# A change to a kernel

A Trainium2 kernel in raw Bass for eight cores. Each change is traced through the code before it is run; then its result is given, and at the end why.

## The inputs

The reference program's inputs, by name, type and shape, before any split over the cores:

~~~text
L0_attn_x: float32 [4, 4096, 1024]
L0_attn_wq: float32 [1024, 1024]
L0_attn_wk: float32 [256, 1024]
L0_attn_wv: float32 [256, 1024]
L0_attn_wo: float32 [1024, 1024]
L0_attn_q_norm_w: float32 [64]
L0_attn_k_norm_w: float32 [64]
L0_ffn_W_r: float32 [1024, 1024]
L0_ffn_W_k: float32 [1024, 1024]
L0_ffn_W_v: float32 [1024, 1024]
L0_ffn_mu_r: float32 [1024]
L0_ffn_mu_k: float32 [1024]
~~~

## The kernel

This version passes the check below. Parts that the changes do not touch are left out, as marked.

~~~python
import numpy as np
import concourse.bass as bass
import concourse.mybir as mybir
from concourse.bass_utils import run_bass_kernel_spmd
F32 = mybir.dt.float32
AF = mybir.ActivationFunctionType
ALU = mybir.AluOpType
D = 1024
NCH = 8
NH = 16
HD = 64
B, L = 4, 4096
CORE_T = 2048
HALO = 16
TILE = 512
NT = CORE_T // TILE
TT = TILE + HALO
BLOCKS = [(0, 112), (112, 112), (224, 112), (336, 112), (448, 64)]
NSTEP = 2 * len(BLOCKS)
NU = 11
NLOAD = 22
NEG = -1e30
SHIFT = 8.0
def _consts():
    c = {}
    sl = np.array([2.0 ** (-0.5 * (h + 1)) for h in range(NH)], dtype=np.float64)
    m = np.full((128, 2, 2, 4, 112), NEG, dtype=np.float64)
    for i in range(112):
        for j in range(i, i + 17):
            for pair in range(2):
                for par in range(2):
                    for r in range(4):
                        m[j, pair, par, r, i] = sl[2 * pair + par + 4 * r] * (j - i - 16) - SHIFT
    c["mask"] = m.astype(np.float32).reshape(128, 1792)
    p = np.arange(128)
    c["blk"] = ((p[:, None] // 64) == (p[None, :] // 64)).astype(np.float32) / 64.0
    selq = np.zeros((128, 64), dtype=np.float32)
    selqt = np.zeros((128, 256), dtype=np.float32)
    for par in range(2):
        for half in range(2):
            selq[64 * half:64 * half + 64, 32 * par + 2 * par + half] = 1.0 / 64.0
            for j in range(4):
                selqt[32 * j + 2 * par + half, 128 * par + 64 * half:128 * par + 64 * half + 64] = 1.0
    c["selq"], c["selqt"] = selq, selqt
    return c
QA11, QA12, QA22, QS3, QS1, QS2, QS4 = range(7)
KQ, QM, QL, F0, F1, R0, R1, O0, O1, W0, W1 = range(NU)
XN, XK, XR, AT, KA = range(5)
PROD = [XN, XN, XN, XK, XK, XR, XR, AT, AT, KA, KA]
LOADS = [[0, 1], [2, 3], [4], [6, 7], [8, 9], [10, 11], [12, 13], [14, 15], [16, 17], [18, 19], [20, 21]]
VLOAD = 5
def build_program():
    nc = bass.Bass("TRN2", target_bir_lowering=False, dynamic_dma_scratch_size=1024)
    xin = nc.dram_tensor("xin", [D, CORE_T + HALO], F32, kind="ExternalInput").ap()
    yout = nc.dram_tensor("yout", [D, CORE_T], F32, kind="ExternalOutput").ap()
    w_all = nc.dram_tensor("w_all", [NLOAD * 128, 2048], F32, kind="ExternalInput").ap()
    c_mask = nc.dram_tensor("c_mask", [128, 1792], F32, kind="ExternalInput").ap()
    c_blk = nc.dram_tensor("c_blk", [128, 128], F32, kind="ExternalInput").ap()
    c_selq = nc.dram_tensor("c_selq", [128, 64], F32, kind="ExternalInput").ap()
    c_selqt = nc.dram_tensor("c_selqt", [128, 256], F32, kind="ExternalInput").ap()
    c_vec = nc.dram_tensor("c_vec", [128, 32], F32, kind="ExternalInput").ap()
    sb = lambda name, shape: nc.alloc_sbuf_tensor(name, shape, F32).ap()
    pm = lambda name, shape: nc.alloc_psum_tensor(name, shape, F32).ap()
# ... lines 64 to 72 left out
    u2buf = sb("u2buf", [128, 512])
    u3buf = sb("u3buf", [128, 512])
    kbuf = sb("kbuf", [128, 2 * TT])
    vbuf = sb("vbuf", [128, 5 * 256])
    pbuf = sb("pbuf", [128, 2 * 1024])
    rden = sb("rden", [128, 448])
    ksq = sb("ksq", [128, 2 * TILE])
    khs = sb("khs", [128, 2 * HALO])
    bhd = sb("bhd", [128, 4 * HALO])
    qstd = sb("qstd", [128, TILE])
    sumx = sb("sumx", [128, TT])
    sumsq = sb("sumsq", [128, TT])
    lna = sb("lna", [128, TT])
    lnb = sb("lnb", [128, TT])
    mask = sb("mask", [128, 1792])
    blk = sb("blk", [128, 128])
    selq = sb("selq", [128, 64])
    selqt = sb("selqt", [128, 256])
    vec = sb("vec", [128, 32])
    onesd = sb("onesd", [128, 128])
    ones64 = sb("ones64", [128, 64])
    psS = pm("psS", [128, 1024])
    psN = pm("psN", [128, 512])
    psO = pm("psO", [128, 512])
    psD = [pm("psD0", [128, 512]), pm("psD1", [128, 512]), pm("psD2", [128, 512]), pm("psD3", [128, 512])]
    SCALE, EPS_LN, EPS_RMS, ZERO, FIRST = (vec[:, i:i + 1] for i in range(5))
    QNW, KNW = vec[:, 5:6], vec[:, 6:7]
    MUR = [vec[:, 8 + i:9 + i] for i in range(NCH)]
    MUK = [vec[:, 16 + i:17 + i] for i in range(NCH)]
    v3 = lambda ap, n: ap.rearrange("p (c t) -> p c t", t=n)
    ch = lambda buf, ci: buf[:, TILE * ci: TILE * ci + TILE]
    xnc = lambda ci, lo, n: xn[:, TT * ci + lo: TT * ci + lo + n]
    xn3, xry3, xkr3, kact3, qbuf3 = v3(xn, TT), v3(xry, TILE), v3(xkr, TILE), v3(kact, TILE), v3(qbuf, TILE)
    kbuf3, ct3, mask4 = v3(kbuf, TT), v3(pbuf, TILE), v3(mask, 448)
    RAW = {XN: xn3[:, :, HALO:TT], XK: xkr3, XR: xry3, AT: qbuf3, KA: kact3}
    def tparts(tt, prod):
        t4 = tbufs[(5 * tt + prod) % 2].rearrange("p (k c t) -> p k c t", k=4, c=4)
        t3 = t4[:, 2] if prod == XN else RAW[prod][:, 0:4, 256:512]
        return t4[:, 0], t4[:, 1], t3, t4[:, 3]
    sqparts = [kact, tbufs[1]]
    def quarter(j, row, col):
        tok = slice(256 * col, 256 * col + 256)
        if j == KQ:
            ktok = slice(HALO + 256 * col, HALO + 256 * col + 256)
            return [(0, 256, kbuf3[:, row:row + 1, ktok]), (256, 512, qbuf3[:, 4 * row:4 * row + 1, tok])]
        if j == QM:
            return [(0, 512, qbuf3[:, 4 * row + 1:4 * row + 3, tok])]
        if j == QL:
            return [(0, 256, qbuf3[:, 4 * row + 3:4 * row + 4, tok])]
        if j in (F0, F1):
            return [(0, 512, kact3[:, 4 * row + 2 * (j - F0):4 * row + 2 * (j - F0) + 2, tok])]
        if j in (R0, R1):
            return [(0, 512, xkr3[:, 4 * row + 2 * (j - R0):4 * row + 2 * (j - R0) + 2, tok])]
        return [(0, 512, ct3[:, 2 * row:2 * row + 2, tok])]
    width = lambda j: 256 * len(LOADS[j])
    sem = lambda name: nc.semaphore(name).__enter__()
    s_const, s_vec, s_init, s_x = sem("const"), sem("vec"), sem("init"), sem("x")
    s_x0 = [[sem("x0h%dc%d" % (h, i)) for i in range(NCH)] for h in range(2)]
    s_wa, s_sumx = sem("wa"), sem("sumx")
    s_w = [sem("w0"), sem("w1"), sem("w2"), sem("w3")]
    s_s12, s_s34 = sem("s12"), sem("s34")
    s_free = [sem("free%d" % i) for i in range(4)]
    s_p1, s_p6, s_p2, s_p7, s_p4, s_p3 = (sem(n) for n in ("p1", "p6", "p2", "p7", "p4", "p3"))
    s_p1c, s_u2, s_u3, s_c22, s_c11 = (sem(n) for n in ("p1c", "u2", "u3", "c22", "c11"))
    s_t = sem("tparts")
    s_xsq, s_sums, s_stat = sem("xsq"), sem("sums"), sem("stat")
    s_msq, s_var, s_std, s_xn = sem("msq"), sem("var"), sem("std"), sem("xn")
    s_lnsq, s_lnadd = sem("lnsq"), sem("lnadd")
    s_ksq, s_kss, s_kstd, s_kn = sem("ksq"), sem("kss"), sem("kstd"), sem("kn")
    s_bhd, s_kh, s_khsq, s_khss, s_khstd = sem("bhd"), sem("kh"), sem("khsq"), sem("khss"), sem("khstd")
    s_qsq, s_qss, s_qstd, s_qrec = sem("qsq"), sem("qss"), sem("qstd"), sem("qrec")
    s_bc, s_bco, s_qn = sem("bc"), sem("bco"), sem("qn")
    s_vmm, s_v, s_halo, s_xk, s_xr = sem("vmm"), sem("v"), sem("halo"), sem("xk"), sem("xr")
    s_s, s_mask, s_exp, s_pv, s_att = sem("s"), sem("mask"), sem("exp"), sem("pv"), sem("att")
    s_kact, s_r = sem("kact"), sem("r")
    s_xres, s_post, s_y = sem("xres"), sem("post"), sem("y")
    PARTS = [(0, HALO + 256), (HALO + 256, 256)]
    PART_PS = [(psS[:, 0:HALO + 256], psS[:, 512:768 + HALO]), (psN[:, 0:256], psO[:, 0:256])]
    order = []
    for tt in range(NT):
        for j in range(NU):
            order += [("G1", tt, j), ("G2", tt, j), ("G3", tt, j)]
            if j == QL:
                order += [("V", tt, g) for g in range(5)] + [("BC", tt, c) for c in (0, 2, 4, 6)]
    BANK = {job: (i % 4, i // 4) for i, job in enumerate(order)}
    def sync_program(e):
        def load_w(tt, pos):
            n = NLOAD * tt + pos
            dst = wslots[n % 4][:, 0:2048]
            e.dma_start(out=dst, in_=w_all[128 * pos:128 * pos + 128, :]).then_inc(s_w[n % 4], 16)
        xin3 = xin.rearrange("(c p) t -> p c t", p=128)
        yout3 = yout.rearrange("(c p) t -> p c t", p=128)
        for h, (lo, n) in enumerate(PARTS):
            for ci in range(NCH):
# ... lines 167 to 179 left out
        for tt in range(NT):
# ... lines 181 to 232 left out
    def tensor_program(e):
        def bank(job):
            b, n = BANK[job]
            if n > 0:
                e.wait_ge(s_free[b], n)
            return psD[b]
        def product(tt, j, group, quad, rhs, first):
            ps = psD[BANK[group, tt, j][0]]
            for i, pos in enumerate(LOADS[j]):
                slot = wslots[(NLOAD * tt + pos) % 4]
                for c in range(4):
                    mm = e.matmul(ps[:, 256 * i:256 * i + 256],
                                  slot[:, 512 * quad + 128 * c:512 * quad + 128 * c + 128], rhs[:, c, :],
                                  start=(first and i == 0 and c == 0), stop=(c == 3), skip_group_check=True)
            return mm
        def front(tt, j):
            prod = PROD[j]
            bank(("G1", tt, j))
            if tt == 0 and j == KQ:
                e.wait_ge(s_wa, 32)
            else:
                for pos in LOADS[j]:
                    n = NLOAD * tt + pos
                    e.wait_ge(s_w[n % 4], 16 * (n // 4 + 1))
            if j == KQ:
                e.wait_ge(s_xn, 2 * tt + 1)
            elif j == F0:
                e.wait_ge(s_xk, tt + 1)
            elif j == R0:
                e.wait_ge(s_xr, tt + 1)
            elif j == O0:
                e.wait_ge(s_att, NSTEP * tt + NSTEP)
            elif j == W0:
                e.wait_ge(s_kact, 4 * tt + 4)
            product(tt, j, "G1", QA11, RAW[prod][:, 0:4, 0:256], True).then_inc(s_p1, 1)
        def weighed(tt, j):
            return (NLOAD - 1) * tt + LOADS[j][-1] + (1 if j <= QL else 0)
        def p6(tt, j):
            t = 4 * (5 * tt + PROD[j])
            bank(("G2", tt, j))
            e.wait_ge(s_s12, weighed(tt, j))
            e.wait_ge(s_t, t + 2)
            product(tt, j, "G2", QS2, tparts(tt, PROD[j])[1], True).then_inc(s_p6, 1)
        def p5(tt, j):
            bank(("G3", tt, j))
            product(tt, j, "G3", QS1, tparts(tt, PROD[j])[0], True)
        def p2(tt, j):
            if j == KQ:
                e.wait_ge(s_xn, 2 * tt + 2)
            e.wait_ge(s_p1c, NU * tt + j + 1)
            product(tt, j, "G1", QA12, RAW[PROD[j]][:, 4:8, 0:256], False).then_inc(s_p2, 1)
        def p7(tt, j):
            e.wait_ge(s_u2, NU * tt + j + 1)
            e.wait_ge(s_t, 4 * (5 * tt + PROD[j]) + 3)
            e.wait_ge(s_s34, weighed(tt, j))
            product(tt, j, "G2", QS3, tparts(tt, PROD[j])[2], False).then_inc(s_p7, 1)
        def p4(tt, j):
            e.wait_ge(s_u3, NU * tt + j + 1)
            e.wait_ge(s_t, 4 * (5 * tt + PROD[j]) + 4)
            product(tt, j, "G2", QA22, tparts(tt, PROD[j])[3], False).then_inc(s_p4, 1)
        def p3(tt, j):
            e.wait_ge(s_c22, NU * tt + j + 1)
            product(tt, j, "G3", QS4, RAW[PROD[j]][:, 4:8, 256:512], False).then_inc(s_p3, 1)
        def values_mm(tt, g):
            qoff, qlen = BLOCKS[g]
            ps = bank(("V", tt, g))
            n = NLOAD * tt + VLOAD
            wv = wslots[n % 4]
            if g == 0:
                e.wait_ge(s_w[n % 4], 16 * (n // 4 + 1))
            for ci in range(NCH):
                mm = e.matmul(ps[0:qlen + HALO, 0:256], xnc(ci, qoff, qlen + HALO),
                              wv[:, 256 * ci:256 * ci + 256], start=(ci == 0), stop=(ci == NCH - 1))
            mm.then_inc(s_vmm, 1)
        def scores(tt, st):
            qoff, qlen = BLOCKS[st // 2]
            kw, pair = qlen + HALO, st % 2
            if st == 0:
                e.wait_ge(s_qn, 8 * tt + 8)
                e.wait_ge(s_kn, tt + 1)
            if tt + st > 0:
                e.wait_ge(s_mask, NSTEP * tt + st)
            for par in range(2):
                q4 = qbuf3[64 * par:64 * par + 64, pair:8:2, qoff:qoff + qlen]
                mm = e.matmul(psS[0:kw, 512 * par:512 * par + 4 * qlen],
                              kbuf[64 * par:64 * par + 64, TT * pair + qoff:TT * pair + qoff + kw],
                              q4, start=True, stop=True)
            mm.then_inc(s_s, 1)
        def weigh(tt, st):
            qoff, qlen = BLOCKS[st // 2]
            kw, pair = qlen + HALO, st % 2
            e.wait_ge(s_exp, NSTEP * tt + st + 1)
            if st == 0:
                e.wait_ge(s_v, tt + 1)
            if tt + st > 0:
                e.wait_ge(s_att, NSTEP * tt + st)
            for par in range(2):
                p4 = pbuf[0:kw, 1024 * (st % 2) + 448 * par:1024 * (st % 2) + 448 * par + 4 * qlen]
                e.matmul(psN[64 * par:64 * par + 64, 0:4 * qlen],
                         vbuf[0:kw, 256 * (st // 2) + 128 * pair + 64 * par:256 * (st // 2) + 128 * pair + 64 * par + 64],
                         p4, start=True, stop=True)
            for par in range(2):
                p4 = pbuf[0:kw, 1024 * (st % 2) + 448 * par:1024 * (st % 2) + 448 * par + 4 * qlen]
                mm = e.matmul(psO[64 * par:64 * par + 64, 0:4 * qlen], ones64[0:kw, :],
                              p4, start=True, stop=True)
            mm.then_inc(s_pv, 1)
        def attend(tt, st):
            if st + 1 < NSTEP:
                scores(tt, st + 1)
            weigh(tt, st)
        e.wait_ge(s_init, 1)
        for h, (lo, n) in enumerate(PARTS):
            for ci in range(NCH):
                e.wait_ge(s_xsq, NCH * h + ci + 1)
                e.matmul(PART_PS[h][1], onesd[:, :], sqparts[h][:, n * ci:n * ci + n],
                         start=(ci == 0), stop=(ci == NCH - 1))
            e.wait_ge(s_sumx, h + 1)
            e.matmul(PART_PS[h][0], onesd[:, :], sumx[:, lo:lo + n], start=True, stop=True).then_inc(s_stat, 1)
        front(0, KQ)
        for tt in range(NT):
            if tt == 0:
                p2(tt, KQ)
                slot = wslots[0]
                e.wait_ge(s_bhd, 1)
                for i, (quad, rhs) in enumerate(((QA11, xn3[:, 0:4, 0:HALO]), (QA12, xn3[:, 4:8, 0:HALO]))):
                    for c in range(4):
                        e.matmul(psN[:, 0:HALO], slot[:, 512 * quad + 128 * c:512 * quad + 128 * c + 128],
                                 rhs[:, c, :], start=(i == 0 and c == 0), stop=(i == 1 and c == 3))
                e.wait_ge(s_s12, 1)
                for i, (quad, rhs) in enumerate(((QS1, xn3[:, 0:4, 0:HALO]), (QA22, v3(bhd, HALO)))):
                    for c in range(4):
                        mm = e.matmul(psO[:, 0:HALO], slot[:, 512 * quad + 128 * c:512 * quad + 128 * c + 128],
                                      rhs[:, c, :], start=(i == 0 and c == 0), stop=(i == 1 and c == 3))
                mm.then_inc(s_kh, 1)
            p6(tt, KQ)
            p5(tt, KQ)
# ... lines 369 to 371 left out
            front(tt, QM)
            p4(tt, KQ)
            p3(tt, KQ)
            if tt == 0:
# ... lines 376 to 378 left out
            for ko in range(2):
                e.wait_ge(s_ksq, tt + 1)
                e.matmul(psS[:, 512 * ko:512 * ko + 512], blk[:, :], ch(ksq, ko),
                         start=True, stop=True).then_inc(s_kss, 1)
            if tt == 0:
                e.wait_ge(s_khsq, 1)
                e.matmul(psN[:, 0:2 * HALO], blk[:, :], khs[:, :], start=True, stop=True).then_inc(s_khss, 1)
            p2(tt, QM)
            p7(tt, QM)
            front(tt, QL)
            p4(tt, QM)
            p3(tt, QM)
            p6(tt, QL)
# ... lines 392 to 394 left out
            values_mm(tt, 0)
            p4(tt, QL)
            p3(tt, QL)
            values_mm(tt, 1)
            e.wait_ge(s_qsq, 3 * tt + 3)
            if tt == 0:
                e.wait_ge(s_khstd, 1)
            for par in range(2):
                for i in range(4):
                    mm = e.matmul(psN[32 * i:32 * i + 32, :], selq[:, 32 * par:32 * par + 32],
                                  ch(kact, 2 * i + par), start=(par == 0), stop=(par == 1))
            mm.then_inc(s_qss, 1)
            for g in range(2, 5):
                values_mm(tt, g)
            e.wait_ge(s_qrec, tt + 1)
            for i in range(4):
                ps = bank(("BC", tt, 2 * i))
                e.matmul(ps[:, :], selqt[32 * i:32 * i + 32, 0:128], qstd[32 * i:32 * i + 32, :],
                         start=True, stop=True).then_inc(s_bc, 1)
            e.wait_ge(s_kstd, tt + 1)
            for i in range(4):
                ps = [psS[:, 0:512], psS[:, 512:1024], psN[:, :], psO[:, :]][i]
                e.matmul(ps, selqt[32 * i:32 * i + 32, 128:256], qstd[32 * i:32 * i + 32, :],
                         start=True, stop=True).then_inc(s_bco, 1)
            front(tt, F0)
            p6(tt, F0)
# ... lines 421 to 426 left out
            attend(tt, 1)
            p4(tt, F0)
            p3(tt, F0)
            attend(tt, 2)
# ... lines 431 to 436 left out
            front(tt, R0)
            p4(tt, F1)
            attend(tt, 5)
            p3(tt, F1)
# ... lines 441 to 447 left out
            attend(tt, 8)
            p4(tt, R0)
            p3(tt, R0)
            attend(tt, 9)
# ... lines 452 to 455 left out
            front(tt, O0)
            p4(tt, R1)
            p3(tt, R1)
            p6(tt, O0)
# ... lines 460 to 463 left out
            if tt + 1 < NT:
                e.wait_ge(s_sums, tt + 1)
                e.matmul(psN[:, :], onesd[:, :], sumx[:, HALO:TT], start=True, stop=True)
                e.matmul(psO[:, :], onesd[:, :], sumsq[:, HALO:TT], start=True, stop=True).then_inc(s_stat, 1)
            p4(tt, O0)
            p3(tt, O0)
            for j in (O1, W0, W1):
# ... lines 471 to 476 left out
                elif tt + 1 < NT:
                    front(tt + 1, KQ)
                p4(tt, j)
                p3(tt, j)
    def vector_program(e):
        def bcast(row, n):
            return row.unsqueeze(1).broadcast_to([128, n, row.shape[1]])
        def u2(tt, j):
            w, n = width(j), NU * tt + j
            e.drain()
            e.wait_ge(s_p6, n + 1)
            e.wait_ge(s_p1c, n + 1)
            e.tensor_tensor(u2buf[:, 0:w], psD[BANK["G2", tt, j][0]][:, 0:w], p1bufs[n % 2][:, 0:w],
                            op=ALU.add).then_inc(s_u2, 1)
        def u3(tt, j):
            w, n = width(j), NU * tt + j
            e.drain()
            e.wait_ge(s_p7, n + 1)
            e.tensor_tensor(u3buf[:, 0:w], psD[BANK["G2", tt, j][0]][:, 0:w], p1bufs[n % 2][:, 0:w],
                            op=ALU.add).then_inc(s_u3, 1)
            e.drain()
            for lo, hi, dst in quarter(j, 1, 1):
                op = e.tensor_tensor(dst, v3(psD[BANK["G3", tt, j][0]][:, lo:hi], 256), v3(u3buf[:, lo:hi], 256),
                                     op=ALU.add)
            op.then_inc(s_c22, 1)
        def c21(tt, j):
            n, b = NU * tt + j, BANK["G2", tt, j][0]
            e.wait_ge(s_p4, n + 1)
            for lo, hi, dst in quarter(j, 1, 0):
                op = e.tensor_tensor(dst, v3(psD[b][:, lo:hi], 256), v3(p1bufs[n % 2][:, lo:hi], 256), op=ALU.add)
            op.then_inc(s_free[b], 1)
        def c12(tt, j):
            n, b = NU * tt + j, BANK["G3", tt, j][0]
            e.wait_ge(s_p3, n + 1)
            for lo, hi, dst in quarter(j, 0, 1):
                op = e.tensor_tensor(dst, v3(psD[b][:, lo:hi], 256), v3(u2buf[:, lo:hi], 256), op=ALU.add)
            op.then_inc(s_free[b], 1)
        def t12(tt, prod):
            raw, (t1, t2, _, _) = RAW[prod], tparts(tt, prod)
            e.tensor_tensor(t1, raw[:, 0:4, 256:512], raw[:, 0:4, 0:256], op=ALU.subtract).then_inc(s_t, 1)
            e.drain()
            e.tensor_tensor(t2, raw[:, 4:8, 256:512], t1, op=ALU.subtract).then_inc(s_t, 1)
        def t3(tt, prod):
            raw = RAW[prod]
            e.tensor_tensor(tparts(tt, prod)[2], raw[:, 4:8, 256:512], raw[:, 0:4, 256:512],
                            op=ALU.subtract).then_inc(s_t, 1)
        def t4(tt, prod):
            _, t2, _, t4_ = tparts(tt, prod)
            e.drain()
            e.tensor_tensor(t4_, RAW[prod][:, 4:8, 0:256], t2, op=ALU.subtract).then_inc(s_t, 1)
        def shift_diff(c):
            e.tensor_tensor(xry3[:, c:c + 2, :], xn3[:, c:c + 2, HALO:TT], xn3[:, c:c + 2, HALO - 1:TT - 1],
                            op=ALU.subtract)
        def mix(dst, mu, ci):
            return e.scalar_tensor_tensor(ch(dst, ci), ch(xry, ci), mu[ci], xnc(ci, HALO - 1, TILE),
                                          op0=ALU.mult, op1=ALU.add)
        def k_reciprocal(i):
            e.reciprocal(ksq[:, 256 * i:256 * i + 256], ksq[:, 256 * i:256 * i + 256])
        def v_copy(tt, g):
            b, n = BANK["V", tt, g]
            kw = BLOCKS[g][1] + HALO
            e.wait_ge(s_vmm, 5 * tt + g + 1)
            e.tensor_copy(vbuf[0:kw, 256 * g:256 * g + 256], psD[b][0:kw, 0:256]).then_inc(s_free[b], 1)
        def add_mask(tt, st):
            qlen = BLOCKS[st // 2][1]
            kw, pair = qlen + HALO, st % 2
            e.wait_ge(s_s, NSTEP * tt + st + 1)
            if NSTEP * tt + st >= 2:
                e.wait_ge(s_pv, NSTEP * tt + st - 1)
            if st < 2 and tt > 0:
                e.wait_ge(s_post, 10 * tt)
            for par in range(2):
                sc = v3(psS[0:kw, 512 * par:512 * par + 4 * qlen], qlen)
                mk = v3(mask[0:kw, 896 * pair + 448 * par:896 * pair + 448 * par + 448], 112)[:, :, 0:qlen]
                pb = v3(pbuf[0:kw, 1024 * (st % 2) + 448 * par:1024 * (st % 2) + 448 * par + 4 * qlen], qlen)
                op = e.scalar_tensor_tensor(pb, sc, SCALE[0:kw, :], mk, op0=ALU.mult, op1=ALU.add)
            op.then_inc(s_mask, 1)
        def normalise(tt, st):
            qoff, qlen = BLOCKS[st // 2]
            e.wait_ge(s_pv, NSTEP * tt + st + 1)
            e.reciprocal(rden[:, 0:4 * qlen], psO[:, 0:4 * qlen])
            e.drain()
            e.tensor_tensor(qbuf3[:, st % 2:8:2, qoff:qoff + qlen], v3(psN[:, 0:4 * qlen], qlen),
                            v3(rden[:, 0:4 * qlen], qlen), op=ALU.mult).then_inc(s_att, 1)
        def post_o(tt, j):
            if j == O0:
                e.wait_ge(s_xres, 16 * (tt + 1))
            e.drain()
            for row in range(2):
                y = xry3[:, 4 * row + 2 * (j - O0):4 * row + 2 * (j - O0) + 2, :]
                e.tensor_tensor(y, y, ct3[:, 2 * row:2 * row + 2, :], op=ALU.add).then_inc(s_post, 1)
        def post_w(tt, j, row, lo, hi):
            e.wait_ge(s_r, 4 * tt + 4)
            e.wait_ge(s_c11, 4 * tt + 2 + j - W0 + 1)
            e.drain()
            st = slice(4 * row + 2 * (j - W0), 4 * row + 2 * (j - W0) + 2)
            c = ct3[:, 2 * row:2 * row + 2, lo:hi]
            e.tensor_tensor(c, c, xkr3[:, st, lo:hi], op=ALU.mult)
            e.drain()
            e.tensor_tensor(xry3[:, st, lo:hi], xry3[:, st, lo:hi], c, op=ALU.add).then_inc(s_post, 1)
        def sums_x(i):
            x3, s3 = xn3[:, :, HALO:TT], v3(ksq, TILE)
            if i == 0:
                e.tensor_tensor(s3, x3[:, 0:2, :], x3[:, 2:4, :], op=ALU.add)
            elif i < 3:
                e.drain()
                e.tensor_tensor(s3, s3, x3[:, 2 + 2 * i:4 + 2 * i, :], op=ALU.add)
            else:
                e.drain()
                e.tensor_tensor(sumx[:, HALO:TT], ch(ksq, 0), ch(ksq, 1), op=ALU.add)
        def ln_variance(n, ps, lo, hi):
            e.wait_ge(s_msq, n)
            e.scalar_tensor_tensor(lnb[:, lo:hi], ps, EPS_LN, lna[:, lo:hi],
                                   op0=ALU.add, op1=ALU.subtract).then_inc(s_var, 1)
        def ln_centre(c0, c1, ps, lo, hi):
            x = xn3[:, c0:c1, lo:hi]
            e.tensor_tensor(x, x, bcast(ps, c1 - c0), op=ALU.subtract)
        def ln_reciprocal(n, lo, hi):
            e.wait_ge(s_std, n)
            e.reciprocal(lnb[:, lo:hi], lna[:, lo:hi])
        def ln_scale(c0, c1, lo, hi):
            x = xn3[:, c0:c1, lo:hi]
            return e.tensor_tensor(x, x, bcast(lnb[:, lo:hi], c1 - c0), op=ALU.mult)
        e.memset(onesd[:, :], 1.0 / float(D))
        e.memset(ones64[:, :], 1.0).then_inc(s_init, 1)
        e.wait_ge(s_vec, 16)
        (l0, n0), (l1, n1) = PARTS
        ln_variance(1, PART_PS[0][1], 0, n0)
        ln_centre(0, 4, PART_PS[0][0], 0, n0)
        ln_centre(4, 8, PART_PS[0][0], 0, n0)
        ln_reciprocal(1, 0, n0)
        ln_variance(2, PART_PS[1][1], l1, TT)
        e.drain()
        ln_scale(0, 4, 0, n0).then_inc(s_xn, 1)
        ln_scale(4, 8, 0, n0).then_inc(s_xn, 1)
        ln_centre(0, 8, PART_PS[1][0], l1, TT)
        e.drain()
        e.tensor_tensor(v3(bhd, HALO), xn3[:, 4:8, 0:HALO], xn3[:, 0:4, 0:HALO], op=ALU.subtract).then_inc(s_bhd, 1)
        ln_reciprocal(2, l1, TT)
        e.drain()
        ln_scale(0, 8, l1, TT)
        e.drain()
        t12(0, XN)
        t3(0, XN)
        t4(0, XN)
        for tt in range(NT):
# ... lines 623 to 656 left out
            if tt == 0:
# ... lines 658 to 660 left out
                e.scalar_tensor_tensor(kbuf3[:, :, 0:HALO], kbuf3[:, :, 0:HALO], KNW,
                                       v3(khs, HALO), op0=ALU.mult, op1=ALU.mult)
            e.drain()
            e.scalar_tensor_tensor(kbuf3[:, :, HALO:TT], kbuf3[:, :, HALO:TT], KNW,
                                   v3(ksq, TILE), op0=ALU.mult, op1=ALU.mult).then_inc(s_kn, 1)
            v_copy(tt, 2)
            e.wait_ge(s_qstd, tt + 1)
# ... lines 668 to 670 left out
            v_copy(tt, 4)
            e.drain().then_inc(s_v, 1)
            for i in range(4):
                b = BANK["BC", tt, 2 * i][0]
                e.wait_ge(s_bc, 4 * tt + i + 1)
                e.scalar_tensor_tensor(ch(qbuf, 2 * i), ch(qbuf, 2 * i), QNW, psD[b][:, :],
                                       op0=ALU.mult, op1=ALU.mult).then_inc(s_free[b], 1)
            e.drain().then_inc(s_qn, 4)
            for i in range(4):
                ps = [psS[:, 0:512], psS[:, 512:1024], psN[:, :], psO[:, :]][i]
                e.wait_ge(s_bco, 4 * tt + i + 1)
                e.scalar_tensor_tensor(ch(qbuf, 2 * i + 1), ch(qbuf, 2 * i + 1), QNW, ps,
                                       op0=ALU.mult, op1=ALU.mult).then_inc(s_qn, 1)
            t3(tt, XK)
            t4(tt, XK)
            u2(tt, F0)
            add_mask(tt, 0)
            mix(xry, MUR, 0)
            mix(xry, MUR, 1)
            add_mask(tt, 1)
            normalise(tt, 0)
            u3(tt, F0)
            add_mask(tt, 2)
            normalise(tt, 1)
            c21(tt, F0)
            mix(xry, MUR, 2)
            mix(xry, MUR, 3)
            c12(tt, F0)
            add_mask(tt, 3)
            normalise(tt, 2)
            u2(tt, F1)
            mix(xry, MUR, 4)
            mix(xry, MUR, 5)
            add_mask(tt, 4)
            normalise(tt, 3)
            mix(xry, MUR, 6)
            mix(xry, MUR, 7).then_inc(s_xr, 1)
            e.drain()
            e.tensor_copy(xn3[:, :, 0:HALO], xn3[:, :, TILE:TT]).then_inc(s_halo, 1)
            u3(tt, F1)
            add_mask(tt, 5)
            normalise(tt, 4)
            t12(tt, XR)
            c21(tt, F1)
            add_mask(tt, 6)
            normalise(tt, 5)
            t3(tt, XR)
            t4(tt, XR)
            c12(tt, F1)
            u2(tt, R0)
            add_mask(tt, 7)
            normalise(tt, 6)
            add_mask(tt, 8)
            normalise(tt, 7)
            u3(tt, R0)
            add_mask(tt, 9)
            normalise(tt, 8)
            c21(tt, R0)
            c12(tt, R0)
            normalise(tt, 9)
            u2(tt, R1)
            e.drain()
            t12(tt, AT)
            t3(tt, AT)
            u3(tt, R1)
            if tt + 1 < NT:
                e.wait_ge(s_x, 16 * (tt + 1))
                for i in range(4):
                    sums_x(i)
            else:
                t4(tt, AT)
            c21(tt, R1)
            if tt + 1 < NT:
                e.wait_ge(s_lnsq, 2 * tt + 1)
                e.drain()
                e.tensor_tensor(ksq[:, :], pbuf[:, 0:1024], pbuf[:, 1024:2048], op=ALU.add).then_inc(s_lnadd, 1)
            c12(tt, R1)
            if tt + 1 < NT:
                e.wait_ge(s_lnsq, 2 * tt + 2)
                e.tensor_tensor(pbuf[:, 0:1024], pbuf[:, 0:1024], pbuf[:, 1024:2048], op=ALU.add)
                e.drain()
                e.tensor_tensor(ksq[:, :], ksq[:, :], pbuf[:, 0:1024], op=ALU.add)
            u2(tt, O0)
            if tt + 1 < NT:
# ... lines 755 to 761 left out
            if tt + 1 < NT:
                ln_variance(tt + 3, psO[:, :], HALO, TT)
            t4(tt, KA)
            c12(tt, O0)
# ... lines 766 to 768 left out
            if tt + 1 < NT:
                ln_centre(0, 4, psN[:, :], HALO, TT)
                ln_reciprocal(tt + 3, HALO, TT)
            u3(tt, O1)
            if tt + 1 < NT:
                ln_centre(4, 8, psN[:, :], HALO, TT)
            c21(tt, O1)
            c12(tt, O1)
# ... lines 777 to 797 left out
    def scalar_program(e):
        def p1_copy(tt, j):
            w, n = width(j), NU * tt + j
            e.wait_ge(s_p1, n + 1)
            e.copy(p1bufs[n % 2][:, 0:w], psD[BANK["G1", tt, j][0]][:, 0:w]).then_inc(s_p1c, 1)
        def c11(tt, j):
            n, b = NU * tt + j, BANK["G1", tt, j][0]
            e.wait_ge(s_p2, n + 1)
            if j == O0 and tt + 1 < NT:
                e.wait_ge(s_sums, tt + 1)
            if j > O0:
                e.wait_ge(s_post, 10 * tt + (2, 4, 7)[j - O1])
            for lo, hi, dst in quarter(j, 0, 0):
                op = e.copy(dst, v3(psD[b][:, lo:hi], 256))
            op.then_inc(s_free[b], 1)
            if j >= O0:
                e.drain().then_inc(s_c11, 1)
        def finished(tt, j):
            b, n = BANK["G3", tt, j]
            e.wait_ge(s_free[b], n + 1)
            e.drain()
        def exps(tt, st):
            qlen = BLOCKS[st // 2][1]
            kw = qlen + HALO
            e.wait_ge(s_mask, NSTEP * tt + st + 1)
            pb = v3(pbuf[0:kw, 1024 * (st % 2):1024 * (st % 2) + 896], 448)[:, :, 0:4 * qlen]
            bias = FIRST if tt == 0 and st < 2 else ZERO
            e.activation(pb, pb, AF.Exp, bias=bias[0:kw, :]).then_inc(s_exp, 1)
        def square_relu(tt, j):
            finished(tt, j)
            for row in range(2):
                k = kact3[:, 4 * row + 2 * (j - F0):4 * row + 2 * (j - F0) + 2, :]
                e.activation(k, k, AF.Relu)
                e.drain()
                e.activation(k, k, AF.Square).then_inc(s_kact, 1)
        def sigmoid(tt, j):
            finished(tt, j)
            for row in range(2):
                r = xkr3[:, 4 * row + 2 * (j - R0):4 * row + 2 * (j - R0) + 2, :]
                e.activation(r, r, AF.Sigmoid).then_inc(s_r, 1)
        def ln_square(n, ps, lo, hi):
            e.wait_ge(s_stat, n)
            e.activation(lna[:, lo:hi], ps, AF.Square).then_inc(s_msq, 1)
        def ln_std(n, lo, hi):
            e.wait_ge(s_var, n)
            e.activation(lna[:, lo:hi], lnb[:, lo:hi], AF.Sqrt).then_inc(s_std, 1)
        for h, (lo, n) in enumerate(PARTS):
            for ci in range(NCH):
                e.wait_ge(s_x0[h][ci], 16)
# ... lines 847 to 855 left out
        for tt in range(NT):
            c11(tt, KQ)
            p1_copy(tt, QM)
            finished(tt, KQ)
            e.activation(v3(ksq, TILE), kbuf3[:, :, HALO:TT], AF.Square).then_inc(s_ksq, 1)
            if tt == 0:
                e.wait_ge(s_kh, 1)
                for ko in range(2):
                    ps = (psN, psO)[ko]
                    e.copy(kbuf[:, TT * ko:TT * ko + HALO], ps[:, 0:HALO])
                    op = e.activation(khs[:, HALO * ko:HALO * ko + HALO], ps[:, 0:HALO], AF.Square)
                op.then_inc(s_khsq, 1)
            e.activation(kact3[:, 0:8:4, :], qbuf3[:, 0:8:4, :], AF.Square).then_inc(s_qsq, 1)
            c11(tt, QM)
            e.wait_ge(s_kss, 2 * tt + 2)
            e.activation(ksq[:, :], psS[:, :], AF.Sqrt, bias=EPS_RMS).then_inc(s_kstd, 1)
            if tt == 0:
                e.wait_ge(s_khss, 1)
                e.activation(khs[:, :], psN[:, 0:2 * HALO], AF.Sqrt, bias=EPS_RMS).then_inc(s_khstd, 1)
            p1_copy(tt, QL)
            finished(tt, QM)
            for row in range(2):
                st = slice(4 * row + 1, 4 * row + 3)
                op = e.activation(kact3[:, st, :], qbuf3[:, st, :], AF.Square)
            op.then_inc(s_qsq, 1)
            c11(tt, QL)
            finished(tt, QL)
            e.activation(kact3[:, 3:8:4, :], qbuf3[:, 3:8:4, :], AF.Square).then_inc(s_qsq, 1)
            e.wait_ge(s_qss, tt + 1)
            e.activation(qstd[:, :], psN[:, :], AF.Sqrt, bias=EPS_RMS).then_inc(s_qstd, 1)
            p1_copy(tt, F0)
            exps(tt, 0)
            c11(tt, F0)
            exps(tt, 1)
            p1_copy(tt, F1)
            exps(tt, 2)
            exps(tt, 3)
            square_relu(tt, F0)
            exps(tt, 4)
            c11(tt, F1)
            exps(tt, 5)
            p1_copy(tt, R0)
            exps(tt, 6)
            square_relu(tt, F1)
            exps(tt, 7)
            c11(tt, R0)
            exps(tt, 8)
            p1_copy(tt, R1)
            exps(tt, 9)
            sigmoid(tt, R0)
            if tt + 1 < NT:
                e.wait_ge(s_s, NSTEP * tt + NSTEP)
                e.copy(kbuf3[:, :, 0:HALO], kbuf3[:, :, TILE:TT])
                e.wait_ge(s_x, 16 * (tt + 1))
                e.wait_ge(s_pv, NSTEP * tt + NSTEP)
                e.activation(v3(pbuf, TILE), xn3[:, 0:4, HALO:TT], AF.Square).then_inc(s_lnsq, 1)
            c11(tt, R1)
            p1_copy(tt, O0)
            if tt + 1 < NT:
                e.wait_ge(s_lnadd, tt + 1)
                e.activation(v3(pbuf, TILE), xn3[:, 4:8, HALO:TT], AF.Square).then_inc(s_lnsq, 1)
            sigmoid(tt, R1)
            c11(tt, O0)
            p1_copy(tt, O1)
            if tt + 1 < NT:
                ln_square(tt + 3, psN[:, :], HALO, TT)
                ln_std(tt + 3, HALO, TT)
            c11(tt, O1)
            p1_copy(tt, W0)
            c11(tt, W0)
            p1_copy(tt, W1)
            c11(tt, W1)
            if tt + 1 < NT:
                p1_copy(tt + 1, KQ)
    def gpsimd_program(e):
        def weight_sums(n, first, second):
            a11, a12, a22, a21, s1, s2, s4 = (wslots[n % 4][:, 512 * i:512 * i + 512] for i in range(7))
            if first:
                e.tensor_tensor(s1, a21, a22, op=ALU.add)
                e.drain()
                e.tensor_tensor(s2, s1, a11, op=ALU.subtract).then_inc(s_s12, 1)
            if second:
                e.tensor_tensor(a21, a11, a21, op=ALU.subtract)
                e.drain()
                e.tensor_tensor(s4, a12, s2, op=ALU.subtract).then_inc(s_s34, 1)
# ... lines 941 to 950 left out
        for n in range(2):
            e.wait_ge(s_w[n], 16)
            weight_sums(n, True, False)
        for n in range(2):
            weight_sums(n, False, True)
        for tt in range(NT):
            for pos in range(2 if tt == 0 else 0, NLOAD):
# ... lines 958 to 960 left out
                e.wait_ge(s_w[n % 4], 16 * (n // 4 + 1))
                weight_sums(n, True, True)
    with nc.Block() as block:
        block.sync(sync_program)
# ... lines 965 to 969 left out
_NC_CACHE = [None]
def kernel(L0_attn_x, L0_attn_wq, L0_attn_wk, L0_attn_wv, L0_attn_wo,
# ... lines 972 to 974 left out
    def units(w, half):
        w = np.asarray(w, dtype=np.float32)
        out = []
        for u in range(half // 128):
            quads = [w[r * half + 128 * u:r * half + 128 * u + 128, 512 * c:512 * c + 512]
                     for r, c in ((0, 0), (0, 1), (1, 1), (1, 0))]
            q = np.stack([a.T.reshape(4, 128, 128) for a in quads])
            out.append(q.transpose(2, 0, 1, 3).reshape(128, 2048))
        return out
# ... lines 984 to 989 left out
    for c in range(8):
# ... lines 991 to 1001 left out
        vec[:, 5] = np.tile(np.asarray(L0_attn_q_norm_w, dtype=np.float32), 2)
        vec[:, 6] = np.tile(np.asarray(L0_attn_k_norm_w, dtype=np.float32), 2)
# ... lines 1004 to 1020 left out
~~~

## The check

Each version is built for the chip and then run in the instruction-level simulator with its race detector on. The run must end, and the outputs must be finite and agree with the reference within bounds. A version can fail by a data race, a semaphore race, a deadlock, NaN or inf, wrong values, a read of memory that it has not written, or a refusal by the build. The simulator fills memory that was never written with NaN and refuses most reads of bytes that still belong to an earlier tile. The race detector takes semaphore waits and drains, with what follows from them, as order. Queue order serves between TensorE's matmuls and transposes, except in the row-tile case below; on another engine it does not order a compute instruction's write after an earlier compute instruction's read, whatever the distance. It also counts as data races, when nothing orders them, two engines on one PSUM bank and 32-partition quadrant, reads included; two matmuls from different row tiles of one tiling mode into one bank and quadrant; and two Pool instructions in which different Q7 cores both read or both write the same 16 partitions, the cores being counted from each operand's start partition. A wait on an engine's compute instruction covers its earlier compute instructions. Most reads of SBUF or PSUM bytes last written under another tensor's name are refused, padding included.

## Change 1, to the kernel above

~~~diff
--- before.py
+++ after.py
@@ -16,7 +16,8 @@
 NT = CORE_T // TILE
 TT = TILE + HALO
 BLOCKS = [(0, 112), (112, 112), (224, 112), (336, 112), (448, 64)]
-NSTEP = 2 * len(BLOCKS)
+NB = len(BLOCKS)
+NSTEP = 2 * NB
 NU = 11
 NLOAD = 22
 NEG = -1e30
@@ -90,7 +91,7 @@
     selqt = sb("selqt", [128, 256])
     vec = sb("vec", [128, 32])
     onesd = sb("onesd", [128, 128])
-    ones64 = sb("ones64", [128, 64])
+    ones32 = sb("ones32", [128, 32])
     psS = pm("psS", [128, 1024])
     psN = pm("psN", [128, 512])
     psO = pm("psO", [128, 512])
@@ -143,6 +144,7 @@
     s_qsq, s_qss, s_qstd, s_qrec = sem("qsq"), sem("qss"), sem("qstd"), sem("qrec")
     s_bc, s_bco, s_qn = sem("bc"), sem("bco"), sem("qn")
     s_vmm, s_v, s_halo, s_xk, s_xr = sem("vmm"), sem("v"), sem("halo"), sem("xk"), sem("xr")
+    s_ncopy, s_den = sem("ncopy"), sem("den")
     s_s, s_mask, s_exp, s_pv, s_att = sem("s"), sem("mask"), sem("exp"), sem("pv"), sem("att")
     s_kact, s_r = sem("kact"), sem("r")
     s_xres, s_post, s_y = sem("xres"), sem("post"), sem("y")
@@ -261,7 +263,7 @@
             elif j == R0:
                 e.wait_ge(s_xr, tt + 1)
             elif j == O0:
-                e.wait_ge(s_att, NSTEP * tt + NSTEP)
+                e.wait_ge(s_att, NB * tt + NB)
             elif j == W0:
                 e.wait_ge(s_kact, 4 * tt + 4)
             product(tt, j, "G1", QA11, RAW[prod][:, 0:4, 0:256], True).then_inc(s_p1, 1)
@@ -325,17 +327,23 @@
             if st == 0:
                 e.wait_ge(s_v, tt + 1)
             if tt + st > 0:
-                e.wait_ge(s_att, NSTEP * tt + st)
+                e.wait_ge(s_ncopy, NSTEP * tt + st)
             for par in range(2):
                 p4 = pbuf[0:kw, 1024 * (st % 2) + 448 * par:1024 * (st % 2) + 448 * par + 4 * qlen]
-                e.matmul(psN[64 * par:64 * par + 64, 0:4 * qlen],
-                         vbuf[0:kw, 256 * (st // 2) + 128 * pair + 64 * par:256 * (st // 2) + 128 * pair + 64 * par + 64],
-                         p4, start=True, stop=True)
-            for par in range(2):
-                p4 = pbuf[0:kw, 1024 * (st % 2) + 448 * par:1024 * (st % 2) + 448 * par + 4 * qlen]
-                mm = e.matmul(psO[64 * par:64 * par + 64, 0:4 * qlen], ones64[0:kw, :],
+                mm = e.matmul(psN[64 * par:64 * par + 64, 0:4 * qlen],
+                              vbuf[0:kw, 256 * (st // 2) + 128 * pair + 64 * par:256 * (st // 2) + 128 * pair + 64 * par + 64],
                               p4, start=True, stop=True)
             mm.then_inc(s_pv, 1)
+            if pair == 1:
+                if tt + st > 1:
+                    e.wait_ge(s_att, NB * tt + st // 2)
+                for par in range(2):
+                    for k in range(2):
+                        g = 32 * (2 * par + k)
+                        mm = e.matmul(psO[g:g + 32, 0:4 * qlen], ones32[0:kw, :],
+                                      pbuf[0:kw, 1024 * k + 448 * par:1024 * k + 448 * par + 4 * qlen],
+                                      start=True, stop=True)
+                mm.then_inc(s_den, 1)
         def attend(tt, st):
             if st + 1 < NSTEP:
                 scores(tt, st + 1)
@@ -541,8 +549,8 @@
             qlen = BLOCKS[st // 2][1]
             kw, pair = qlen + HALO, st % 2
             e.wait_ge(s_s, NSTEP * tt + st + 1)
-            if NSTEP * tt + st >= 2:
-                e.wait_ge(s_pv, NSTEP * tt + st - 1)
+            if tt + st > 1:
+                e.wait_ge(s_den, NB * tt + st // 2)
             if st < 2 and tt > 0:
                 e.wait_ge(s_post, 10 * tt)
             for par in range(2):
@@ -551,13 +559,18 @@
                 pb = v3(pbuf[0:kw, 1024 * (st % 2) + 448 * par:1024 * (st % 2) + 448 * par + 4 * qlen], qlen)
                 op = e.scalar_tensor_tensor(pb, sc, SCALE[0:kw, :], mk, op0=ALU.mult, op1=ALU.add)
             op.then_inc(s_mask, 1)
-        def normalise(tt, st):
-            qoff, qlen = BLOCKS[st // 2]
-            e.wait_ge(s_pv, NSTEP * tt + st + 1)
+        def normalise(tt, b):
+            qoff, qlen = BLOCKS[b]
+            e.wait_ge(s_den, NB * tt + b + 1)
+            e.wait_ge(s_ncopy, NSTEP * tt + 2 * b + 2)
             e.reciprocal(rden[:, 0:4 * qlen], psO[:, 0:4 * qlen])
             e.drain()
-            e.tensor_tensor(qbuf3[:, st % 2:8:2, qoff:qoff + qlen], v3(psN[:, 0:4 * qlen], qlen),
-                            v3(rden[:, 0:4 * qlen], qlen), op=ALU.mult).then_inc(s_att, 1)
+            for k in range(2):
+                for row in range(0, 128, 32):
+                    g = 64 * (row // 64) + 32 * k
+                    q = qbuf3[row:row + 32, k:8:2, qoff:qoff + qlen]
+                    op = e.tensor_tensor(q, q, v3(rden[g:g + 32, 0:4 * qlen], qlen), op=ALU.mult)
+            op.then_inc(s_att, 1)
         def post_o(tt, j):
             if j == O0:
                 e.wait_ge(s_xres, 16 * (tt + 1))
@@ -598,7 +611,7 @@
             x = xn3[:, c0:c1, lo:hi]
             return e.tensor_tensor(x, x, bcast(lnb[:, lo:hi], c1 - c0), op=ALU.mult)
         e.memset(onesd[:, :], 1.0 / float(D))
-        e.memset(ones64[:, :], 1.0).then_inc(s_init, 1)
+        e.memset(ones32[:, :], 1.0).then_inc(s_init, 1)
         e.wait_ge(s_vec, 16)
         (l0, n0), (l1, n1) = PARTS
         ln_variance(1, PART_PS[0][1], 0, n0)
@@ -688,46 +701,41 @@
             mix(xry, MUR, 0)
             mix(xry, MUR, 1)
             add_mask(tt, 1)
-            normalise(tt, 0)
             u3(tt, F0)
             add_mask(tt, 2)
-            normalise(tt, 1)
+            normalise(tt, 0)
             c21(tt, F0)
             mix(xry, MUR, 2)
             mix(xry, MUR, 3)
             c12(tt, F0)
             add_mask(tt, 3)
-            normalise(tt, 2)
             u2(tt, F1)
             mix(xry, MUR, 4)
             mix(xry, MUR, 5)
             add_mask(tt, 4)
-            normalise(tt, 3)
+            normalise(tt, 1)
             mix(xry, MUR, 6)
             mix(xry, MUR, 7).then_inc(s_xr, 1)
             e.drain()
             e.tensor_copy(xn3[:, :, 0:HALO], xn3[:, :, TILE:TT]).then_inc(s_halo, 1)
             u3(tt, F1)
             add_mask(tt, 5)
-            normalise(tt, 4)
             t12(tt, XR)
             c21(tt, F1)
             add_mask(tt, 6)
-            normalise(tt, 5)
+            normalise(tt, 2)
             t3(tt, XR)
             t4(tt, XR)
             c12(tt, F1)
             u2(tt, R0)
             add_mask(tt, 7)
-            normalise(tt, 6)
             add_mask(tt, 8)
-            normalise(tt, 7)
+            normalise(tt, 3)
             u3(tt, R0)
             add_mask(tt, 9)
-            normalise(tt, 8)
             c21(tt, R0)
             c12(tt, R0)
-            normalise(tt, 9)
+            normalise(tt, 4)
             u2(tt, R1)
             e.drain()
             t12(tt, AT)
@@ -823,6 +831,10 @@
             pb = v3(pbuf[0:kw, 1024 * (st % 2):1024 * (st % 2) + 896], 448)[:, :, 0:4 * qlen]
             bias = FIRST if tt == 0 and st < 2 else ZERO
             e.activation(pb, pb, AF.Exp, bias=bias[0:kw, :]).then_inc(s_exp, 1)
+        def take(tt, st):
+            qoff, qlen = BLOCKS[st // 2]
+            e.wait_ge(s_pv, NSTEP * tt + st + 1)
+            e.copy(qbuf3[:, st % 2:8:2, qoff:qoff + qlen], v3(psN[:, 0:4 * qlen], qlen)).then_inc(s_ncopy, 1)
         def square_relu(tt, j):
             finished(tt, j)
             for row in range(2):
@@ -886,28 +898,38 @@
             p1_copy(tt, F0)
             exps(tt, 0)
             c11(tt, F0)
+            take(tt, 0)
             exps(tt, 1)
             p1_copy(tt, F1)
+            take(tt, 1)
             exps(tt, 2)
+            take(tt, 2)
             exps(tt, 3)
             square_relu(tt, F0)
+            take(tt, 3)
             exps(tt, 4)
             c11(tt, F1)
+            take(tt, 4)
             exps(tt, 5)
             p1_copy(tt, R0)
+            take(tt, 5)
             exps(tt, 6)
             square_relu(tt, F1)
+            take(tt, 6)
             exps(tt, 7)
             c11(tt, R0)
+            take(tt, 7)
             exps(tt, 8)
             p1_copy(tt, R1)
+            take(tt, 8)
             exps(tt, 9)
+            take(tt, 9)
             sigmoid(tt, R0)
             if tt + 1 < NT:
                 e.wait_ge(s_s, NSTEP * tt + NSTEP)
                 e.copy(kbuf3[:, :, 0:HALO], kbuf3[:, :, TILE:TT])
                 e.wait_ge(s_x, 16 * (tt + 1))
-                e.wait_ge(s_pv, NSTEP * tt + NSTEP)
+                e.wait_ge(s_den, NB * tt + NB)
                 e.activation(v3(pbuf, TILE), xn3[:, 0:4, HALO:TT], AF.Square).then_inc(s_lnsq, 1)
             c11(tt, R1)
             p1_copy(tt, O0)
~~~

### Trace

1. The diff, in order.
 - `NB = 5`, `NSTEP = 10`: no value changes.
 - `ones64` [128,64] becomes `ones32` [128,32]; its memset follows, still carrying `s_init`.
 - New semaphores `s_ncopy` and `s_den`.
 - `front` at O0 waits `s_att >= NB*tt + NB`.
 - `weigh`: waits `s_ncopy` for psN; `s_pv` moves to the numerator matmuls; at pair 1, four 32-row denominator matmuls write psO and increment `s_den`.
 - `add_mask`: waits `s_den`, with guard `tt + st > 1`.
 - `normalise`: once per block, reading psO on all partitions, then `rden` and `qbuf` in 32-row pieces.
 - The vector schedule has five `normalise` calls instead of ten.
 - `take` on ScalarE copies psN into `qbuf`; ten calls are interleaved.
 - The scalar wait before squaring into `pbuf` becomes `s_den >= NB*tt + NB`.

2. `ones32` against its readers. The memset fills [128,32] and increments `s_init`, and the tensor program opens with `e.wait_ge(s_init, 1)`. The matmuls use `ones32[0:kw, :]` with kw 128 or 80, so the output has 32 rows, matching `psO[g:g + 32, ...]`. No printed use of `ones64` survives.

3. Denominator layout. For par and k, g = 64·par + 32·k: (0,0) at 0, (0,1) at 32, (1,0) at 64, (1,1) at 96. All four quadrants are written, 448 columns for a full block and 256 for the last. Both inputs of every one of these matmuls start at partition 0, so no two row tiles are involved. In `normalise`, `g = 64 * (row // 64) + 32 * k` picks par = row // 64 and pair k. The values are the right ones: all 32 rows of a group hold the same sum.

4. Is `pbuf` of the even step still intact when the odd step's denominators read it? For st = 1, the matmuls read buffer 0 (step 0) and buffer 1 (step 1). Buffer 0 is next written by `add_mask(2)`, which waits `s_den >= 1`, incremented by the last of these matmuls. `add_mask(3)` also needs 1; steps 8 and 9 need 4. Buffer 0's exp was covered by the `s_exp` wait of the earlier `weigh`. This order holds.

5. The guard `tt + st > 1` skips tt = 1, st = 0, where `s_den >= 5` would be wanted. For that step `e.wait_ge(s_post, 10 * tt)` remains; moreover the vector engine has already passed `normalise(0, 4)`, which waits `s_den >= 5`. All denominator reads of tile 0 are therefore finished. tt = 0, st = 1 has no earlier use of buffer 1 by attention. This gap is covered.

6. `weigh` and psN. Step 1 waits `s_ncopy >= 1`, step 9 waits 9, and tt = 1 step 0 waits 10. Each `take` reads psN after `s_pv >= st + 1`, so ScalarE's read and TensorE's next write alternate. For psO, st = 1 in tile 0 has no `s_att` wait; the prior psO reader was the fourth broadcast product, and `scores(0, 0)` waited `s_qn >= 8`. At st = 3 the wait is `s_att >= 1`, and at tt = 1, st = 1 it is 5. Neither bank has a loose pair.

7. `take` writes `qbuf3[:, st % 2:8:2, qoff:qoff + qlen]`, the same region that `scores(st)` read as queries. `s_pv` comes from `weigh(st)`, issued after `scores(st)`, and a wait on an engine's compute instruction covers its earlier compute instructions. `scores(st + 1)` touches the other pair or another block. Overwriting is ordered.

8. Could the added waits form a cycle? `weigh(1)` needs `take(0)`, which follows `exps(0)` and `c11(F0)`. `weigh(2)` needs `take(1)`, after `p1_copy(F1)`; `exps(2)` already stood after that copy and `weigh(2)` already needed it. `take(5)` follows `p1_copy(R0)`, whose `front(tt, R0)` precedes `attend(tt, 5)`. `take(6)` follows `square_relu(F1)`, which needs `c12(F1)`; `p3(tt, F1)` is issued after `attend(5)`, and `exps(7)` already stood behind the same call. On VectorE, `add_mask(8)` waits `s_den >= 4` from `weigh(7)`, which needs `s_ncopy >= 7` and `s_att >= 3`; `normalise(2)` comes earlier in the vector program. `weigh(9)` needs `s_att >= 4`, from `normalise(3)` after `add_mask(8)`. Some tensor lines (421 to 426, 431 to 436, 441 to 447, 452 to 455) are left out, so their exact placement is not asserted; the printed lines show no cycle.

9. `rden` reuse. The next block's reciprocal overwrites bytes read by the previous multiplies. Before it stands `s_den >= b + 1`, whose matmuls waited `s_att >= b`, incremented by the last multiply. Ordered. The read after the reciprocal has an `e.drain()`.

10. The new multiply: `e.tensor_tensor(q, q, v3(rden[g:g + 32, ...], qlen), op=ALU.mult)` with `q = qbuf3[row:row + 32, ...]`. The old version's first input was `psN`, so only one input lay in SBUF, and both started at partition 0. Now both inputs are SBUF tensors. The eight pairs of start partitions are:
 - k = 0: (0,0), (32,0), (64,64), (96,64);
 - k = 1: (0,32), (32,32), (64,96), (96,96).

11. Is a pair such as q at 32 and `rden` at 0 allowed? The Trainium skill's VectorE page states that the compiler back end compares the start partitions of the SBUF inputs of `tensor_tensor` and refuses the instruction, error NCC_IBIR297, when they differ. Four of the eight differ: (32,0), (96,64), (0,32), (96,64+32 is equal, so not this one).

12. Correcting the count in step 11: the unequal pairs are (32,0) and (96,64) at k = 0, and (0,32) and (64,96) at k = 1. They are four per block, in every block and tile. No condition on data, timing or width skips them. Starts at multiples of 32 make each side legal alone, but not together.

13. The same page describes such an instruction as one that can hang the chip with a later VectorE instruction reading through the second interface in the same quadrant when nothing separates them. Here the multiplies follow each other with no drain. That would be met only if the build let the kernel through.

14. Remaining edits. `front(O0)` waits 5 per tile, matching five `s_att` increments per tile. The scalar squaring into `pbuf` waits `s_den >= NB*tt + NB`, after all matmuls reading `pbuf`. The AT products read `qbuf` after `normalise(4)`, which itself waited `s_ncopy >= 10`, so ScalarE's writes are covered too. Nothing further fails here.

15. Weighing. Synchronisation, layout and values follow through on the printed lines. The multiply with SBUF inputs at different start partitions is certain on every schedule and is met at the build, before any run. A hang would rank second. The forecast is a refusal by the build.

Verdict before the run: the build refuses it (chance of passing: 5 in 100).

### Result

The version passed the check. It also gave the right result on a Trainium2 chip.

## Why change 1 passed

A near version failed with a data race:

~~~text
RaceCondition: Single-core race (core 0)
WRITE(pbuf) without proper synchronization with prior op READ(pbuf) which is PE instruction #466, but this WRITE is only synchronized with PE instructions through #465.
Prior Instruction I-891 :  PE Matmult out=[dt.float32@psO_set:[[512, 32], [1, 256]]] in=[dt.float32@pbuf_set:[[2048, 80], [1, 256]], dt.float32@ones32_set:[[32, 80], [1, 32]]] start_tensor_calc=True stop_tensor_calc=True tile_size=(128, 32) tile_position=(0, 0) 
Current Instruction I-5800 : ACT Activation out=[dt.float32@pbuf_set:[[2048, 128], [1, 2048]]] in=[dt.float32@xn_set+16:[[4224, 128], [528, 4], [1, 512]], 0, 1, 0] func=ActivationFunctionType.Square  update:S[lnsq]++1
~~~

From that version to this one:

~~~diff
--- before.py
+++ after.py
@@ -930,5 +930,5 @@
                 e.copy(kbuf3[:, :, 0:HALO], kbuf3[:, :, TILE:TT])
                 e.wait_ge(s_x, 16 * (tt + 1))
-                e.wait_ge(s_pv, NSTEP * tt + NSTEP)
+                e.wait_ge(s_den, NB * tt + NB)
                 e.activation(v3(pbuf, TILE), xn3[:, 0:4, HALO:TT], AF.Square).then_inc(s_lnsq, 1)
             c11(tt, R1)
~~~

The easiest break is `pbuf` outliving its numerators. `mm.then_inc(s_pv, 1)` now sits on the numerator matmuls, and the denominators read both `pbuf` halves afterwards. ScalarE's later square overwrites all of `pbuf`, so it must wait `e.wait_ge(s_den, NB * tt + NB)`. `s_den` sits on the last denominator matmul, five per tile.

The near version kept `s_pv`. In its message PE #466 writes `psO` from 80 partitions and 256 columns with `ones32`: a last-block denominator, the first by its position. The write is synchronized only through #465, likely the numerator matmul carrying `s_pv`. In the kernel before the change the same line was safe because `s_pv` was on the last `ones64` matmul.

The SBUF multiplies at unequal partitions were accepted by the build and gave the right result on the chip. That disagrees with the Trainium skill's NCC_IBIR297 statement for this path; why that check did not apply is not shown. The same page's model explains the absence of a hang: `q` moves to another quadrant with every multiply, so each multiply after an unequal one is held until earlier Vector instructions finish. The rules come from the code, the message and that page.

The trace in hindsight. Step 11 went wrong. It took "refuses the instruction, error NCC_IBIR297" as a check that this build runs. The printed code has `target_bir_lowering=False`, but does not show which back-end checks apply; the run shows only that this one did not refuse the kernel. Step 12's "legal alone, but not together" and step 15's "is met at the build" repeat the same error: the build took all four unequal pairs.

Step 13 is false on the printed code. "The multiplies follow each other with no drain" was taken as exposure, without applying the page's held rule. `for row in range(0, 128, 32)` starts `q` in quadrants 0, 1, 2, 3, twice. After each unequal pair, (32,0), (96,64), (0,32) and (64,96), the next `q` starts elsewhere and is held; after the last comes (96,96). So the second-ranked hang is absent from the passing version too.

Step 11's list of differing pairs was garbled; step 12 has the right four. In step 6 the psO reader is VectorE's `scalar_tensor_tensor`, not a product. Steps 4 and 14 closed the `pbuf` order correctly.

To carry over. When a semaphore increment moves ahead of later reads of a shared buffer, move every wait that guards rewriting that buffer to the new last reader or a later compute instruction of its engine, unless the rewriting engine has already passed a wait that covers that reader. For VectorE inputs in unequal quadrants, run the held rule over the next instructions before forecasting a hang.
